# A change to a kernel

A Trainium2 kernel in raw Bass. Each change is traced through the code before it is run; then its result is given, and at the end why.

## The inputs

From the reference program:

~~~python
kernel_name = 'mk_sandwich_d1_jaxref_r8_7156fe'
_drawn_inputs = setup_inputs
def setup_inputs(seed: int=0):
    np.random.seed(seed)
    _w = jnp.asarray
    def _L0_attn_setup():
        import jax, jax.numpy as jnp
        import numpy as np
        N_EMBD = 128
        N_HEAD = 16
        HEAD_SIZE = 64
        LN_EPS = 0.001
        key = jax.random.key(seed)
        ks = jax.random.split(key, 7)
        B, S, D, H, E = (4, 256, N_EMBD, N_HEAD, HEAD_SIZE)
        x = jax.random.normal(ks[0], (B, S, D), dtype=jnp.float32)
        scale = 1.0 / np.sqrt(D)
        Wq = jax.random.normal(ks[1], (H, D, E), dtype=jnp.float32) * scale
        Wk = jax.random.normal(ks[2], (H, D, E), dtype=jnp.float32) * scale
        Wv = jax.random.normal(ks[3], (H, D, E), dtype=jnp.float32) * scale
        Wo = jax.random.normal(ks[4], (H * E, D), dtype=jnp.float32) * scale
        gamma = jnp.ones((D,), dtype=jnp.float32)
        beta = jnp.zeros((D,), dtype=jnp.float32)
        return {'x': x, 'Wq': Wq, 'Wk': Wk, 'Wv': Wv, 'Wo': Wo, 'gamma': gamma, 'beta': beta}
    _L0_attn_in = _L0_attn_setup()
    def _L0_ffn_setup():
        import jax, jax.numpy as jnp
        import numpy as np
        S, B, H, F, E, K = (256, 4, 128, 512, 8, 2)
        key = jax.random.key(seed)
        k1, k2, k3, k4 = jax.random.split(key, 4)
        scale_h = 1.0 / np.sqrt(H)
        scale_f = 1.0 / np.sqrt(F)
        return {'x': jax.random.normal(k1, (S, B, H), dtype=jnp.float32), 'router_w': jax.random.normal(k2, (H, E), dtype=jnp.float32) * scale_h, 'w1': jax.random.normal(k3, (E, H, F), dtype=jnp.float32) * scale_h, 'w2': jax.random.normal(k4, (E, F, H), dtype=jnp.float32) * scale_f}
    _L0_ffn_in = _L0_ffn_setup()
    _d = {'L0_attn_x': _L0_attn_in['x'], 'L0_attn_Wq': _L0_attn_in['Wq'], 'L0_attn_Wk': _L0_attn_in['Wk'], 'L0_attn_Wv': _L0_attn_in['Wv'], 'L0_attn_Wo': _L0_attn_in['Wo'], 'L0_attn_gamma': _L0_attn_in['gamma'], 'L0_attn_beta': _L0_attn_in['beta'], 'L0_ffn_router_w': _L0_ffn_in['router_w'], 'L0_ffn_w1': _L0_ffn_in['w1'], 'L0_ffn_w2': _L0_ffn_in['w2']}
    _x0 = _d['L0_attn_x']
    _d['L0_attn_x'] = jax.random.normal(jax.random.fold_in(jax.random.key(seed), 1), (16, 256, 128), dtype=_x0.dtype)
    del _x0
    return _d
def setup_inputs(seed=0):
    import zlib
    import numpy as np
    out = dict(_drawn_inputs(seed))
    spreads = {'L0_attn_gamma': (1.0, 0.2), 'L0_attn_beta': (0.0, 0.1)}
    factors = {}
    for name, (base, spread) in spreads.items():
        noise = np.random.default_rng([zlib.crc32(name.encode()), seed]).standard_normal(out[name].shape)
        drawn = base * np.exp(spread * noise) if base else spread * noise
        out[name] = jnp.asarray(drawn.astype(out[name].dtype))
    for name, factor in factors.items():
        out[name] = (out[name] * factor).astype(out[name].dtype)
    return out
~~~

## The kernel

This version passes the check below. Parts that the changes do not touch are left out, as marked.

~~~python
from contextlib import ExitStack
import concourse.bass as bass
from concourse import mybir
ALU = mybir.AluOpType
ACT = mybir.ActivationFunctionType
F32 = mybir.dt.float32
F32R = mybir.dt.float32r
BF16 = mybir.dt.bfloat16
U32 = mybir.dt.uint32
I32 = mybir.dt.int32
AX_X = mybir.AxisListType.X
P = 128
LN_EPS = 1e-5
ATT_EPS = 1e-3
MASKED = -3.0e38
def sandwich_kernel(nc, x, wq, wk, wv, wo, gamma, beta, router_w, w1, w2, out):
    B, S, D = x.shape
    H, _, E = wq.shape
    NE, _, F = w1.shape
    T = S // P
    NP = H // 2
    NF = F // P
    NT = B * T
    GT = 4
    NG = NT // GT
    N = NT * P
    K = 2
    CAP = N + P
    TILES = K * NT + NE
    RING = 8
    REC = D + 4
    C_ID, C_GATE = D, D + 1
    SPARE = NE + TILES - K * NT
    assert (D, E, T, NP, F) == (P, P // 2, 2, 8, 512) and NT % GT == 0 and TILES % RING == 0
    x_tiles = x.rearrange("b (t p) d -> b p t d", p=P)
    sent = nc.dram_tensor("sent_rows", ((NE + 1) * CAP, REC), F32, kind="Internal").ap()
    back = nc.dram_tensor("expert_rows", (K * N + SPARE * P, D), F32, kind="Internal").ap()
    back_groups = back[0:K * N, :].rearrange("(r g k p) d -> r g p k d", r=K, k=GT, p=P)
    out_groups = out.rearrange("b (t p) d -> p (b t) d", p=P).rearrange("p (g k) d -> g p k d", k=GT)
    with ExitStack() as ctx:
        def sb(name, shape, dt=F32):
            return ctx.enter_context(nc.sbuf_tensor(name, shape, dt))
        def bank(name):
            return ctx.enter_context(nc.psum_tensor(name, [P, 512], F32))
        sems = {}
        def sem(name):
            if name not in sems:
                sems[name] = ctx.enter_context(nc.semaphore(name))
            return sems[name]
# ... lines 50 to 99 left out
        xf = sb("xf", [P, T, D])
# ... lines 101 to 113 left out
        before = sb("before", [P, 2 * T * NE])
# ... lines 115 to 123 left out
        ones_bf = sb("ones_bf", [P, P], BF16)
        pad_rec = sb("pad_rec", [P, SPARE, REC])
        tile_no = sb("tile_no", [1, TILES])
        ones_row = sb("ones_row", [1, NE])
        cnt_f = sb("cnt_f", [1, NE])
        cnt_i = sb("cnt_i", [1, NE], I32)
        n_tiles = sb("n_tiles", [1, NE])
        ends = sb("ends", [1, NE])
        over, over_n = (prob[0:1, i].rearrange("a h c -> a (h c)")[:, 0:TILES * NE]
                        .rearrange("a (n e) -> a n e", e=NE) for i in range(2))
        tile_e = sb("tile_e", [1, TILES])
        tile_s = sb("tile_s", [1, TILES])
        tile_r = sb("tile_r", [1, TILES])
        expert_of = sb("expert_of", [1, TILES + RING], I32)
        row_of = sb("row_of", [1, TILES], I32)
        pad_row = sb("pad_row", [1, NE], I32)
        got = sb("got", [P, RING, REC])
        gT_hi = sb("gT_hi", [P, 2, P], F32R)
        gT_lo = sb("gT_lo", [P, 2, P], F32R)
        hid = sb("hid", [P, 2, F])
        hidT = sb("hidT", [P, F])
        yo = v_sb[:].rearrange("p t c -> p (t c)")[:, 0:RING * D].rearrange("p (k d) -> p k d", k=RING)
        zz = w1_in[:].rearrange("p e f -> p (e f)").rearrange("p (s r k d) -> p s r k d", s=4, r=K, k=GT)
        y_out = sb("y_out", [P, 2, GT, D])
        S1 = [bank("S1a"), bank("S1b")]
        S0, PT0, PT1, O, M, A = (bank(n) for n in ("S0", "PT0", "PT1", "O", "M", "A"))
        y_mm, y_sb = sem("y_mm"), sem("y_sb")
        s1_mm, s0_mm = sem("s1_mm"), sem("s0_mm")
        mx1, mx0, ex1, ex0 = sem("mx1"), sem("mx0"), sem("ex1"), sem("ex0")
        rc, nrm = sem("rc"), sem("nrm")
        t0_mm, t1_mm = sem("t0_mm"), sem("t1_mm")
        pt0_sb, pt1_sb = sem("pt0_sb"), sem("pt1_sb")
        pv_mm, o_sb = sem("pv_mm"), sem("o_sb")
        got_ld = [sem(f"got_ld{k}") for k in range(RING)]
        back_st = [sem(f"back_st{k}") for k in range(RING)]
        zz_ld = [sem(f"zz_ld{k}") for k in range(4)]
        out_st = [sem(f"out_st{k}") for k in range(2)]
        v_mm, v_done = sem("v_mm"), sem("v_done")
        block = ctx.enter_context(nc.Block())
        LAG = 2
        def over_batches(body):
            def run(eng):
                for b in range(LAG + 1):
                    body(b)
                with eng.Fori(LAG + 1, B - 1) as b:
                    body(b)
                for b in range(B - 1, B + LAG):
                    body(b)
            return run
        def there(b, back=0):
            return not isinstance(b, int) or 0 <= b - back < B
        def at(b, n, size):
            return slice(b * n, b * n + size) if isinstance(b, int) else bass.ds(b * n, size)
        @block.sync
        def _(sp):
# ... lines 179 to 190 left out
            sp.dma_start(w1_in[:], w1.rearrange("e d f -> d e f")).then_inc(sem("w1_ld"), 16)
            for e in range(NE):
                sp.dma_start(w2_sb[:, e], w2[e].rearrange("(c p) d -> p c d", p=P)).then_inc(sem("ffn_ld"), 16)
            sp.wait_ge(sem("pad_ok"), 1)
            sp.dma_start(sent[NE * CAP:NE * CAP + (SPARE - NE) * P, :].rearrange("(k p) c -> p k c", p=P),
                         pad_rec[:, NE:, :]).then_inc(sem("spare_st"), 16)
            def batch(b):
                if there(b, -1) and there(b):
                    sp.wait_ge(sem("xn_done"), b + 1)
                    sp.dma_start(x_in[:], x_tiles[b + 1]).then_inc(sem("x_in_ld"), 16)
                if there(b, 1):
                    if there(b, 2):
                        sp.wait_ge(sem("x1_done"), b - 1)
                    sp.dma_start(x_res[:], x_tiles[b - 1]).then_inc(sem("x_res_ld"), 16)
            over_batches(batch)(sp)
            sp.wait_ge(sem("pads_known"), 1)
            sp.wait_ge(sem("sent_st"), 16 * K * NT)
            for e in range(NE):
                row = sp.value_load(pad_row[0:1, e:e + 1], min_val=0, max_val=NE * CAP - P)
                sp.dma_start(sent[bass.ds(row, P), :], pad_rec[:, e, :]).then_inc(sem("pad_st"), 16)
            sp.wait_ge(sem("pad_st"), 16 * NE)
            sp.wait_ge(sem("spare_st"), 16)
            sp.wait_ge(sem("table_ok"), 1)
            def load_tiles(it, first):
                for k in range(RING):
                    if not first:
                        sp.wait_ge(back_st[k], 16 * it)
                    row = sp.value_load(row_of[0:1, at(it * RING + k, 1, 1)], min_val=0,
                                        max_val=NE * CAP + (SPARE - NE) * P)
                    sp.dma_start(got[:, k, :], sent[bass.ds(row, P), :]).then_inc(got_ld[k], 16)
            load_tiles(0, True)
            with sp.Fori(1, TILES // RING) as it:
                load_tiles(it, False)
            for k in range(RING):
                sp.wait_ge(back_st[k], 16 * (TILES // RING))
            def load_results(g):
                for r in range(K):
                    sp.dma_start(zz[:, g % 4, r], back_groups[r, g]).then_inc(zz_ld[g % 4], 16)
            for g in range(4):
                load_results(g)
            for g in range(NG):
                sp.wait_ge(sem("y_out_done"), g + 1)
                if g + 4 < NG:
                    load_results(g + 4)
                sp.dma_start(out_groups[g], y_out[:, g % 2]).then_inc(out_st[g % 2], 16)
# ... lines 236 to 238 left out
        def _(pe):
            mm = nc.tensor.matmul
            pe.wait_ge(sem("ident_ok"), 1)
            pe.wait_ge(sem("wqk_ld"), 32)
            for n, (src, banks) in enumerate(((wq_in, (S1[0], S1[1])), (wk_in, (S0, PT0)))):
                for c in range(NP):
                    last = nc.tensor.transpose(banks[c // 4][:, (c % 4) * P:(c % 4 + 1) * P],
# ... lines 246 to 248 left out
            for h in range(H):
                r = E * (h % 2)
                last = mm((PT1, O, M, A)[h % 2 * 2 + h // 8][:, (h // 2 % 4) * P:(h // 2 % 4 + 1) * P],
                          wqT[r:r + E, h // 2, :], wkT[r:r + E, h // 2, :], start=True, stop=True)
            last.then_inc(sem("m_mm"), 1)
            def product3(dst, a_hi, a_lo, b_hi, b_lo, start=True):
                mm(dst, a_hi, b_hi, start=start, stop=False, skip_group_check=True)
                mm(dst, a_hi, b_lo, start=False, stop=False, skip_group_check=True)
                return mm(dst, a_lo, b_hi, start=False, stop=True, skip_group_check=True)
            def x_transpose(b):
                pe.wait_ge(sem("xn_done"), b + 1)
                for t in range(T):
                    last = nc.tensor.transpose(M[:, t * P:(t + 1) * P], xn[:, t, :], ident[:])
                last.then_inc(sem("xt_mm"), 1)
            def y_proj(c):
                for k in range(2):
                    h = 2 * c + k
                    last = product3(M[:, k * S:(k + 1) * S], m_hi[:, h, :], m_lo[:, h, :],
                                    xt_hi[:], xt_lo[:], start=(k == 0))
                last.then_inc(y_mm, 1)
            def v_proj(t, half_of_heads):
                cols = slice(half_of_heads * 512, half_of_heads * 512 + 512)
                ts = slice(t * P, (t + 1) * P)
                product3(M[:, :], xt_hi[:, ts], xt_lo[:, ts], wv_hi[:, cols], wv_lo[:, cols]).then_inc(v_mm, 1)
            def scores(c):
                bk = S1[c % 2]
                for k in range(2):
                    mm(bk[:, k * S:(k + 1) * S], yq[:, k, P:S], xt[:], start=(k == 0), stop=False,
                       skip_group_check=True)
                for k in range(2):
                    last = mm(bk[:, k * S + P:(k + 1) * S], ident_bf[:], mask[:], start=False, stop=True,
                              skip_group_check=True)
                last.then_inc(s1_mm, 1)
            def scores0():
                for k in range(2):
                    mm(S0[:, k * P:(k + 1) * P], yq[:, k, 0:P], xt[:, 0:P], start=(k == 0), stop=False,
                       skip_group_check=True)
                for k in range(2):
                    last = mm(S0[:, k * P:(k + 1) * P], ident_bf[:], mask[:], start=False, stop=True,
                              skip_group_check=True)
                last.then_inc(s0_mm, 1)
            def pv(c):
                for t, src, cols in ((0, pT0, slice(0, S)), (1, pT1, slice(P, S))):
                    for k in range(2):
                        h = 2 * c + k
                        last = mm(O[k * E:(k + 1) * E, cols], v_sb[:, t, h * E:(h + 1) * E], src[:, k, :],
                                  start=(t == 0), stop=(t == 1), skip_group_check=True)
                last.then_inc(pv_mm, 1)
            def w_o(c):
                for t in range(T):
                    last = mm(A[:, t * D:(t + 1) * D], hT[:, t * P:(t + 1) * P], wo_sb[:, c, :],
                              start=(c == 0 and t == 0), stop=(c == NP - 1), skip_group_check=True)
                if c == NP - 1:
                    last.then_inc(sem("wo_mm"), 1)
            def p_transpose(par):
                for k in range(2):
                    nc.tensor.transpose(PT0[:, k * S:k * S + P], prob[:, par, k, 0:P], ident[:])
                    last = nc.tensor.transpose(PT0[:, k * S + P:(k + 1) * S], prob[:, par, k, P:2 * P], ident[:])
                last.then_inc(t0_mm, 1)
                for k in range(2):
                    last = nc.tensor.transpose(PT1[:, k * P:(k + 1) * P], prob[:, par, k, 2 * P:3 * P], ident[:])
                last.then_inc(t1_mm, 1)
# ... lines 311 to 327 left out
            def batch(b):
                for j in range(NP):
# ... lines 330 to 344 left out
                    if nxt2 and there(b):
                        if j in (0, 1, 2, 7) and not (first and j == 0):
                            pe.wait_ge(v_done, 4 * b + (5 if j == 7 else j + 2))
                        if j == 5 and there(b, -1):
                            pe.wait_ge(sem("xt_st"), b + 2)
# ... lines 350 to 388 left out
                    if router and j == 3:
                        pe.wait_ge(sem("xfT_sb"), b - 1)
                        for t in range(T):
                            last = mm(M[:, t * NE:(t + 1) * NE], xfT[:, t * P:(t + 1) * P], rw_sb[:],
                                      start=(t == 0), stop=True, skip_group_check=True)
                        last.then_inc(sem("logit_mm"), 1)
                    if there(b):
                        pe.wait_ge(nrm, p + 1)
                        if not (first and j == 0):
                            pe.wait_ge(pt0_sb, p)
                            pe.wait_ge(pt1_sb, p)
                    if there(b, 2) and j == 6:
                        if not there(b):
                            pe.wait_ge(pt1_sb, NP * B)
                            pe.wait_ge(sem("before_sb"), b - 2)
# ... lines 404 to 406 left out
            def rows_before(r):
                pe.wait_ge(sem("sel_ok"), r + 1)
                c = 2 * P
                groups = [(0, [(earlier, 0)]), (1, [(earlier, 1), (ones_bf, 0)]), (2, [(ones_bf, 0), (ones_bf, 1)])]
                for g, terms in groups:
                    for n, (lhs, t) in enumerate(terms):
                        last = mm(PT1[:, c + g * NE:c + (g + 1) * NE], lhs[:], sel_bf[:, t, :],
                                  start=(g == 0), stop=(n == len(terms) - 1), skip_group_check=True)
                last.then_inc(sem("before_mm"), 1)
            over_batches(batch)(pe)
            up_bank, out_bank = (S1[0], S1[1]), (O, M)
            w1h = w1_hi[:].rearrange("p e f -> p (e f)")
            w1l = w1_lo[:].rearrange("p e f -> p (e f)")
            w2f = w2_sb[:].rearrange("p e c d -> p (e c d)")
            assert F == NF * D
            pe.wait_ge(sem("w1_ok"), 1)
            pe.wait_ge(sem("ffn_ld"), 16 * (NE + 1))
            pe.wait_ge(sem("table_ok"), 1)
            def experts(it):
                return nc.values_load_multi_w_load_instructions(
                    expert_of[0:1, at(it, RING, RING + 1)], engines=[mybir.EngineType.PE], min_val=0,
                    max_val=(NE - 1) * F,
                    skip_runtime_bounds_check_because="the table's entries are clamped to the last expert")[1]
            def rows_T(n, k, it, first):
                pe.wait_ge(got_ld[k], 16 * (it + 1))
                if not first:
                    pe.wait_ge(sem("g_split"), n)
                nc.tensor.transpose(PT1[:, 0:P], got[:, k, 0:D], ident[:]).then_inc(sem("gT_mm"), 1)
            def up(n, k, e, first):
                pe.wait_ge(sem("g_split"), n + 1)
                if not first:
                    pe.wait_ge(sem("gelu"), n - 1)
                c = bass.ds(e, F)
                product3(up_bank[k % 2][:, :], gT_hi[:, k % 2, :], gT_lo[:, k % 2, :], w1h[:, c], w1l[:, c])\
                    .then_inc(sem("up_mm"), 1)
            def hidden_T(n, k, first):
                pe.wait_ge(sem("gelu"), n + 1)
                if not first:
                    pe.wait_ge(sem("hidT_sb"), n)
                for c in range(NF):
                    last = nc.tensor.transpose(PT0[:, c * P:(c + 1) * P], hid[:, k % 2, c * P:(c + 1) * P], ident[:])
                last.then_inc(sem("hidT_mm"), 1)
            def down(n, k, e, first):
                pe.wait_ge(sem("hidT_sb"), n + 1)
                if not first:
                    pe.wait_ge(sem("yo_done"), n - 1)
                w2_e = w2f[:, bass.ds(e, F)]
                for c in range(NF):
                    last = mm(out_bank[k % 2][:, 0:D], hidT[:, c * P:(c + 1) * P], w2_e[:, c * D:(c + 1) * D], start=(c == 0), stop=(c == NF - 1))
                last.then_inc(sem("out_mm"), 1)
            rows_T(0, 0, 0, True)
            rows_T(1, 1, 0, False)
            up(0, 0, experts(0)[0], True)
            def ring(it, first, last):
                e = experts(it)
                for k in range(RING):
                    n = it * RING + k
                    hidden_T(n, k, first and k == 0)
                    if not (last and k >= RING - 2):
                        rows_T(n + 2, (k + 2) % RING, it + (k + 2) // RING, False)
                    if not (last and k == RING - 1):
                        up(n + 1, (k + 1) % RING, e[k + 1], first and k == 0)
                    down(n, k, e[k], first and k < 2)
            ring(0, True, False)
            with pe.Fori(1, TILES // RING - 1) as it:
                ring(it, False, False)
            ring(TILES // RING - 1, False, True)
        @block.vector
        def _(dve):
            v = nc.vector
            def stats(kind, src, tiles, done):
                for t in range(tiles):
                    last = v.bn_stats(stat[kind][:, t, :], src[:, t, :])
                return last
            def moments(kind, tiles):
                for t in range(tiles):
                    last = v.bn_aggr(mv[kind][:, t, :], stat[kind][:, t, :])
                return last
            def normalise(kind, dst, src, tiles):
                for t in range(tiles):
                    last = v.tensor_scalar(dst[:, t, :], src[:, t, :], mv[kind][:, t, 0:1], rstd[kind][:, t:t + 1],
                                           ALU.subtract, ALU.mult)
                return last
            def layer_stats(kind, src, tiles, n):
                stats(kind, src, tiles, n)
                dve.drain()
                moments(kind, tiles).then_inc(sem(f"mv_{kind}"), 1)
            dve.wait_ge(sem("x_in_ld"), 16)
            layer_stats("x", x_in, T, 1)
            dve.wait_ge(sem("wT_mm"), 2)
            v.tensor_copy(wkT[:, 0:4, :], S0[:].rearrange("p (c d) -> p c d", c=4))
            v.tensor_copy(wkT[:, 4:8, :], PT0[:].rearrange("p (c d) -> p c d", c=4)).then_inc(sem("wT_sb"), 1)
            dve.wait_ge(sem("rstd_x"), 1)
            normalise("x", xn, x_in, T).then_inc(sem("xn_done"), 1)
# ... lines 501 to 513 left out
            def x_split(b):
                dve.wait_ge(sem("xt_st"), b + 1)
                v.tensor_copy(xt_hi[:], xt_st[:]).then_inc(sem("xt_h"), 1)
                dve.wait_ge(sem("xt_h"), b + 1)
                v.tensor_tensor(xt_lo[:], xt_st[:], xt_hi[:].bitcast(F32), ALU.subtract).then_inc(sem("xt_split"), 1)
            def maxima(p, par):
                dve.wait_ge(s1_mm, p + 1)
                v.tensor_reduce(nmax[:, par, 0:2], S1[par][:].rearrange("p (k t) -> p k t", k=2), AX_X, ALU.max,
                                negate=True).then_inc(mx1, 1)
                dve.wait_ge(s0_mm, p + 1)
                v.tensor_reduce(nmax[:, par, 2:4], S0[:, 0:2 * P].rearrange("p (k t) -> p k t", k=2), AX_X, ALU.max,
                                negate=True).then_inc(mx0, 1)
            x_split(0)
            dve.wait_ge(sem("xt_split"), 1)
            v.tensor_copy(xt[:], xt_st[:]).then_inc(sem("xt_ok"), 1)
            maxima(0, 0)
            def batch(b):
                for j in range(NP):
                    p = NP * b + j
                    par = j % 2
                    if there(b):
# ... lines 535 to 537 left out
                        for k in range(2):
                            v.tensor_scalar(prob[:, par, k, P:3 * P], prob[:, par, k, P:3 * P],
                                            rden[:, par, k:k + 1], None, ALU.mult)
                            q = v.tensor_scalar(prob[:, par, k, 0:P], prob[:, par, k, 0:P],
                                                rden[:, par, 2 + k:3 + k], None, ALU.mult)
                        q.then_inc(nrm, 1)
                        if j < NP - 1 or there(b, -1):
                            maxima(p + 1, (j + 1) % 2)
                    if there(b, 1):
# ... lines 547 to 560 left out
                        dve.wait_ge(t1_mm, p + 1)
                        v.tensor_copy(pT1[:], PT1[:, 0:2 * P].rearrange("p (k s) -> p k s", k=2)).then_inc(pt1_sb, 1)
            def over_e(a):
                return a.unsqueeze(2).broadcast_to([P, T, NE])
            def router(r, j):
                if j == 0:
                    rows = x1[:, at(r, T, T), :]
                    dve.wait_ge(sem("x1_done"), r + 1)
                    for t in range(T):
                        v.bn_stats(stat["f"][:, t, :], rows[:, t, :])
                    dve.drain()
                    moments("f", T).then_inc(sem("mv_f"), 1)
                if j == 1:
                    rows = x1[:, at(r, T, T), :]
                    dve.wait_ge(sem("rstd_f"), r + 1)
                    for t in range(T):
                        q = v.tensor_scalar(xf[:, t, :], rows[:, t, :], mv["f"][:, t, 0:1],
                                            rstd["f"][:, t:t + 1], ALU.subtract, ALU.mult)
                    q.then_inc(sem("xf_done"), 1)
                if j == 3:
                    logits = M[:, 0:T * NE].rearrange("p (t e) -> p t e", t=T)
                    dve.wait_ge(sem("logit_mm"), r + 1)
                    v.tensor_reduce(rmax[:], logits, AX_X, ALU.max)
                    dve.drain()
                    v.tensor_tensor(lg[:], logits, over_e(rmax[:]), ALU.subtract).then_inc(sem("lg_done"), 1)
                if j == 4:
                    dve.wait_ge(sem("rexp"), r + 1)
                    v.tensor_reduce(rsum[:], ex[:], AX_X, ALU.add)
                    dve.drain()
                    v.reciprocal(rrs[:], rsum[:])
                    dve.drain()
                    v.tensor_tensor(pr[:], ex[:], over_e(rrs[:]), ALU.mult)
                    dve.drain()
                    for t in range(T):
                        v.max(top[:, t, :], pr[:, t, :])
                    dve.drain()
                    for t in range(T):
                        v.max_index(topi[:, t, :], top[:, t, :], pr[:, t, :])
                    if not (isinstance(r, int) and r == 0):
                        dve.wait_ge(sem("sent_st"), 16 * K * T * r)
                    for k in range(K):
                        v.tensor_copy(rec[k][:, :, C_GATE], top[:, :, k])
                        v.tensor_copy(rec[k][:, :, C_ID].bitcast(I32), ids[:, k, :])
                if j == 5:
                    dve.drain()
                    v.tensor_copy(topf[:], topi[:])
                    v.tensor_scalar(ids[:], ids[:], float(S), None, ALU.add)
                    dve.drain()
                    for k in range(K):
# ... lines 610 to 612 left out
            def dispatch(r):
                dve.drain()
                v.tensor_tensor(place[:], before[:, 0:T * NE].rearrange("p (t e) -> p t e", t=T),
                                base[:].unsqueeze(1).broadcast_to([P, T, NE]), ALU.add)
                dve.drain()
                v.tensor_tensor(base[:], base[:], before[:, T * NE:(T + 1) * NE], ALU.add)
                for k in range(K):
                    v.tensor_tensor(picked[:, k], place[:], sel[k][:], ALU.mult)
                dve.drain()
                v.tensor_reduce(slot_f[:], picked[:], AX_X, ALU.add)
                dve.drain()
                v.tensor_copy(slot[:], slot_f[:]).then_inc(sem("slot_ok"), 1)
# ... lines 625 to 637 left out
            def tail(b, j):
                if j == 1:
                    dve.wait_ge(sem("wo_mm"), b + 1)
                    v.tensor_tensor(att[:], xn_res[:], A[:, 0:T * D].rearrange("p (t d) -> p t d", t=T), ALU.add)\
                        .then_inc(sem("att_done"), 1)
                    dve.wait_ge(sem("att_done"), b + 1)
                    layer_stats("a", att, T, b + 1)
                if j == 2:
                    dve.wait_ge(sem("rstd_a"), b + 1)
                    normalise("a", z1, att, T).then_inc(sem("z1_done"), 1)
                if j == 4:
                    dve.wait_ge(sem("z2_done"), b + 1)
                    layer_stats("z", z2, T, b + 1)
                if j == 6:
                    dve.wait_ge(sem("rstd_z"), b + 1)
                    normalise("z", z3, z2, T).then_inc(sem("z3_done"), 1)
# ... lines 654 to 656 left out
            def over_tiles(a):
                return a.unsqueeze(1).broadcast_to([1, TILES, NE])
            dve.drain()
            v.tensor_copy(pad_row[:], base[0:1, :]).then_inc(sem("pads_known"), 1)
            v.tensor_tensor(cnt_f[:], base[0:1, :], base0[0:1, :], ALU.subtract)
            dve.drain()
            v.tensor_scalar(cnt_i[:], cnt_f[:], float(P - 1), None, ALU.add)
            dve.drain()
            v.tensor_scalar(cnt_i[:], cnt_i[:], P.bit_length() - 1, None, ALU.logical_shift_right)
            dve.drain()
            v.tensor_copy(n_tiles[:], cnt_i[:])
            dve.drain()
            v.tensor_tensor_scan(ends[:], ones_row[:], n_tiles[:], 0.0, ALU.mult, ALU.add)
            dve.drain()
            v.tensor_tensor(over, over_tiles(ends[:]), tile_no[:].unsqueeze(2).broadcast_to([1, TILES, NE]),
                            ALU.is_le)
            dve.drain()
            v.tensor_reduce(tile_e[:], over, AX_X, ALU.add)
            v.tensor_tensor(over_n, over, over_tiles(n_tiles[:]), ALU.mult)
            dve.drain()
            v.tensor_reduce(tile_s[:], over_n, AX_X, ALU.add)
            v.memset(expert_of[:], 0)
            dve.drain()
            v.tensor_scalar(expert_of[:, 0:TILES], tile_e[:], float(NE - 1), float(F), ALU.min, ALU.mult)
            dve.drain()
            v.tensor_tensor(tile_s[:], tile_no[:], tile_s[:], ALU.subtract)
            v.tensor_scalar(tile_e[:], tile_e[:], float(CAP), None, ALU.mult)
            dve.drain()
            v.tensor_scalar(tile_s[:], tile_s[:], float(P), None, ALU.mult)
            dve.drain()
            v.tensor_tensor(tile_r[:], tile_s[:], tile_e[:], ALU.add)
            dve.drain()
            v.tensor_copy(row_of[:], tile_r[:]).then_inc(sem("table_ok"), 1)
            def split_rows(n, k):
                dve.wait_ge(sem("gT_mm"), n + 1)
                v.tensor_copy(gT_hi[:, k % 2, :], PT1[:, 0:P]).then_inc(sem("g_h"), 1)
                dve.wait_ge(sem("g_h"), n + 1)
                v.tensor_tensor(gT_lo[:, k % 2, :], PT1[:, 0:P], gT_hi[:, k % 2, :].bitcast(F32), ALU.subtract)\
                    .then_inc(sem("g_split"), 1)
            split_rows(0, 0)
            split_rows(1, 1)
            def ring(n0, last):
                for k in range(RING):
                    dve.wait_ge(sem("hidT_mm"), n0 + k + 1)
                    v.tensor_copy(hidT[:], PT0[:]).then_inc(sem("hidT_sb"), 1)
                    if not (last and k >= RING - 2):
                        if isinstance(n0, int) and n0 == 0 and k == 0:
                            dve.wait_ge(sem("up_mm"), 1)
                        split_rows(n0 + k + 2, k)
            ring(0, False)
            with dve.Fori(1, TILES // RING - 1) as it:
                ring(it * RING, False)
            ring(TILES - RING, True)
            for g in range(NG + 1):
                if g < NG:
                    z = zz[:, g % 4]
                    o = f"o{g % 2}"
                    dve.wait_ge(zz_ld[g % 4], 16 * K * (g // 4 + 1))
                    v.tensor_tensor(z[:, 0], z[:, 0], z[:, 1], ALU.add)
                    dve.drain()
# ... lines 717 to 724 left out
                if g >= 1:
# ... lines 726 to 729 left out
                    for t in range(GT):
                        q = v.tensor_scalar(z[:, 0, t, :], z[:, 0, t, :], mv[o][:, t, 0:1], rstd[o][:, t:t + 1],
                                            ALU.subtract, ALU.mult)
                    q.then_inc(sem("zn_done"), 1)
        @block.scalar
        def _(act):
            a = nc.scalar
            act.wait_ge(sem("wT_mm"), 1)
            a.activation(wqT[:, 0:4, :], S1[0][:].rearrange("p (c d) -> p c d", c=4), ACT.Copy)
            a.activation(wqT[:, 4:8, :], S1[1][:].rearrange("p (c d) -> p c d", c=4), ACT.Copy)\
                .then_inc(sem("wT_sb"), 1)
            def xt_copy(b):
                act.wait_ge(sem("xt_mm"), b + 1)
                a.activation(xt_st[:], M[:, 0:S], ACT.Copy).then_inc(sem("xt_st"), 1)
            def y_copy(p):
                act.wait_ge(y_mm, p + 1)
                a.activation(yq[:], M[:].rearrange("p (k s) -> p k s", k=2), ACT.Copy).then_inc(y_sb, 1)
            def exps(p, par):
                act.wait_ge(mx1, p + 1)
                for k in range(2):
                    q = a.activation(prob[:, par, k, P:3 * P], S1[par][:, k * S:(k + 1) * S], ACT.Exp,
                                     bias=nmax[:, par, k:k + 1], accum_out=den[:, par, k:k + 1])
                q.then_inc(ex1, 1)
                act.wait_ge(mx0, p + 1)
                for k in range(2):
                    q = a.activation(prob[:, par, k, 0:P], S0[:, k * P:(k + 1) * P], ACT.Exp,
                                     bias=nmax[:, par, 2 + k:3 + k], accum_out=den[:, par, 2 + k:3 + k])
                q.then_inc(ex0, 1)
            def v_copy(n, t, half_of_heads):
                act.wait_ge(v_mm, n)
                a.activation(v_sb[:, t, half_of_heads * 512:half_of_heads * 512 + 512], M[:], ACT.Copy)\
                    .then_inc(v_done, 1)
            def o_copy(p):
                act.wait_ge(pv_mm, p + 1)
                a.activation(hT[:], O[:, 0:S], ACT.Copy).then_inc(o_sb, 1)
            xt_copy(0)
            y_copy(0)
            v_copy(1, 0, 0)
            v_copy(2, 1, 0)
            act.wait_ge(s0_mm, 1)
            y_copy(1)
            exps(0, 0)
            def batch(b):
                for j in range(NP):
                    p = NP * b + j
                    first = isinstance(b, int) and b == 0
                    if there(b):
                        if j < NP - 2 or there(b, -1):
                            y_copy(p + 2)
                        if j < NP - 1 or there(b, -1):
                            if not (first and j == 0):
                                act.wait_ge(t1_mm, p)
                            exps(p + 1, (j + 1) % 2)
                    if (there(b) and not (first and j == 0)) or (j == 0 and there(b, 1)):
                        o_copy(p - 1)
                    if there(b):
                        if there(b, -1) and j == 4:
                            act.wait_ge(sem("xt_ok"), b + 1)
                            xt_copy(b + 1)
                        if j in (0, 1):
# ... lines 790 to 792 left out
                    if there(b, 2):
                        if j == 2:
                            act.wait_ge(sem("xfT_mm"), b - 1)
                            a.activation(xfT[:], M[:, 0:S], ACT.Copy).then_inc(sem("xfT_sb"), 1)
                        if j == 3:
                            act.wait_ge(sem("lg_done"), b - 1)
                            a.activation(ex[:], lg[:], ACT.Exp).then_inc(sem("rexp"), 1)
                        if j == 5:
                            if there(b, 3):
                                act.wait_ge(sem("sent_st"), 16 * K * T * (b - 2))
                            for k in range(K):
                                q = a.activation(rec[k][:, :, 0:D], xf[:], ACT.Copy)
                            q.then_inc(sem("rec_ok"), 1)
                    if there(b):
                        act.wait_ge(t0_mm, p + 1)
                        a.activation(pT0[:], PT0[:].rearrange("p (k s) -> p k s", k=2), ACT.Copy)\
                            .then_inc(pt0_sb, 1)
            over_batches(batch)(act)
            def gelu(n, k, first):
                act.wait_ge(sem("up_mm"), n + 1)
                if not first:
                    act.wait_ge(sem("hidT_mm"), n - 1)
                a.activation(hid[:, k % 2, :], S1[k % 2][:], ACT.Gelu_apprx_tanh).then_inc(sem("gelu"), 1)
            def ring(it, first, last):
                for k in range(RING):
                    n = it * RING + k
                    if not (last and k == RING - 1):
                        gelu(n + 1, (k + 1) % RING, first and k == 0)
                    act.wait_ge(sem("out_mm"), n + 1)
                    if not first:
                        act.wait_ge(back_st[k], 16 * it)
                    a.activation(yo[:, k, :], (O, M)[k % 2][:, 0:D], ACT.Copy, scale=got[:, k, C_GATE:C_GATE + 1])\
                        .then_inc(sem("yo_done"), 1)
            gelu(0, 0, True)
            ring(0, True, False)
            with act.Fori(1, TILES // RING - 1) as it:
                ring(it, False, False)
            ring(TILES // RING - 1, False, True)
        @block.gpsimd
        def _(pool):
            q = nc.gpsimd
            q.memset(ident[:], 0.0)
            q.memset(half[:], -0.5)
            q.memset(ln_eps[:], LN_EPS)
            q.memset(att_eps[:], ATT_EPS)
            q.memset(mask[:], 0.0).then_inc(sem("p_set"), 1)
            pool.wait_ge(sem("p_set"), 1)
            q.affine_select(out=ident[:], in_=ident[:], compare_op=ALU.not_equal, fill=1.0, base=0,
                            pattern=[[-1, P]], channel_multiplier=1).then_inc(sem("ident_ok"), 1)
            pool.wait_ge(sem("ident_ok"), 1)
            q.tensor_copy(ident_bf[:], ident[:])
# ... lines 844 to 847 left out
            q.memset(ones_row[:], 1.0)
            q.memset(pad_rec[:], 0.0)
            for r in rec:
                q.memset(r[:], 0.0)
            q.iota(iota_e[:], pattern=[[0, T], [1, NE]], base=0, channel_multiplier=0,
                   allow_small_or_imprecise_dtypes=True)
            q.iota(ids[:], pattern=[[N, K], [P, T]], base=0, channel_multiplier=1,
                   allow_small_or_imprecise_dtypes=True)
            q.iota(base0[:], pattern=[[CAP, NE]], base=0, channel_multiplier=0,
                   allow_small_or_imprecise_dtypes=True)
            q.iota(tile_no[:], pattern=[[1, TILES]], base=0, channel_multiplier=0,
                   allow_small_or_imprecise_dtypes=True).then_inc(sem("iota_ok"), 1)
            pool.wait_ge(sem("iota_ok"), 1)
            q.affine_select(out=earlier[:], in_=earlier[:], compare_op=ALU.is_gt, fill=0.0, base=0,
                            pattern=[[1, P]], channel_multiplier=-1).then_inc(sem("consts_ok"), 1)
            q.iota(pad_rec[:, :, C_ID].bitcast(I32), pattern=[[P, SPARE]], base=K * N, channel_multiplier=1)\
                .then_inc(sem("pad_ok"), 1)
            def inverse_root(kind, tiles, eps, n):
                pool.wait_ge(sem(f"mv_{kind}"), n)
                q.tensor_tensor(ve[kind][:, 0:tiles], mv[kind][:, 0:tiles, 1], eps[:, 0:tiles], ALU.add)\
                    .then_inc(sem(f"ve_{kind}"), 1)
                pool.wait_ge(sem(f"ve_{kind}"), n)
                q.tensor_tensor(rstd[kind][:, 0:tiles], ve[kind][:, 0:tiles], half[:, 0:tiles], ALU.pow)\
                    .then_inc(sem(f"rstd_{kind}"), 1)
# ... lines 872 to 879 left out
            def tail(b):
                inverse_root("a", T, att_eps, b + 1)
                if not (isinstance(b, int) and b == B - 1):
                    q.tensor_copy(xn_res[:], xn[:]).then_inc(sem("xn_kept"), 1)
                pool.wait_ge(sem("z1_done"), b + 1)
                q.tensor_tensor(z2[:], z1[:], gamma_t[:], ALU.mult).then_inc(sem("z_g"), 1)
                pool.wait_ge(sem("z_g"), b + 1)
                q.tensor_tensor(z2[:], z2[:], beta_t[:], ALU.add).then_inc(sem("z2_done"), 1)
            def tail_end(b):
                inverse_root("z", T, ln_eps, b + 1)
                pool.wait_ge(sem("z3_done"), b + 1)
                pool.wait_ge(sem("x_res_ld"), 16 * b + 16)
                q.tensor_tensor(x1[:, at(b, T, T), :], x_res[:], z3[:], ALU.add).then_inc(sem("x1_done"), 1)
            def send(r):
                pool.wait_ge(sem("slot_ok"), r + 1)
                pool.wait_ge(sem("rec_ok"), r + 1)
                q.sem_inc(sem("send_turn"), 1)
                for k in range(K):
                    for t in range(T):
                        q.indirect_dma_start(sent, bass.IndirectOffsetOnAxis(ap=slot[:, k, t:t + 1], axis=0),
                                             rec[k][:, t, :], None).then_inc(sem("sent_st"), 16)
            def batch(b):
                if there(b) and there(b, -1):
                    inverse_root("x", T, ln_eps, b + 2)
                if there(b, 2):
                    inverse_root("f", T, ln_eps, b - 1)
                if there(b, 1):
                    tail(b - 1)
                    tail_end(b - 1)
                if there(b, 2):
                    send(b - 2)
            over_batches(batch)(pool)
            def store(n, k):
                pool.wait_ge(sem("yo_done"), n + 1)
                q.sem_inc(sem("store_turn"), 1)
                q.indirect_dma_start(back, bass.IndirectOffsetOnAxis(ap=got[:, k, C_ID:C_ID + 1].bitcast(I32), axis=0),
                                     yo[:, k, :], None).then_inc(back_st[k], 16)
            with pool.Fori(0, TILES // RING) as it:
                for k in range(RING):
                    store(it * RING + k, k)
            for g in range(NG + 1):
                if g < NG:
                    o = f"o{g % 2}"
                    pool.wait_ge(sem("mv_o"), g + 1)
                    q.tensor_tensor(ve[o][:], mv[o][:, :, 1], ln_eps[:], ALU.add).then_inc(sem("ve_o"), 1)
# ... lines 925 to 933 left out
_INS = ["L0_attn_x", "L0_attn_Wq", "L0_attn_Wk", "L0_attn_Wv", "L0_attn_Wo", "L0_attn_gamma", "L0_attn_beta",
        "L0_ffn_router_w", "L0_ffn_w1", "L0_ffn_w2"]
def kernel(**inputs):
    import numpy as np
    import concourse.bacc as bacc
    from concourse.bass_utils import run_bass_kernel_spmd
    nc = bacc.Bacc("TRN2", target_bir_lowering=False, num_devices=1)
    arrays, args = {}, []
    for name in _INS:
        a = np.ascontiguousarray(inputs[name])
        arrays[name] = a
        args.append(nc.dram_tensor(name, a.shape, mybir.dt.from_np(a.dtype), kind="ExternalInput").ap())
    out = nc.dram_tensor("out", arrays["L0_attn_x"].shape, F32, kind="ExternalOutput").ap()
# ... lines 947 to 950 left out
~~~

## The check

Each version is built for the chip and then run in the instruction-level simulator with its race detector on. The run must end, and the outputs must be finite and agree with the reference within bounds. A version can fail by a data race, a semaphore race, a deadlock, NaN or inf, wrong values, a read of memory that it has not written, or a refusal by the build. The simulator fills memory that was never written with NaN and refuses most reads of bytes that still belong to an earlier tile. The race detector takes semaphore waits and drains, with what follows from them, as order. Queue order serves between TensorE's matmuls and transposes, except in the row-tile case below; on another engine it does not order a compute instruction's write after an earlier compute instruction's read, whatever the distance. It also counts as data races, when nothing orders them, two engines on one PSUM bank and 32-partition quadrant, reads included; two matmuls from different row tiles of one tiling mode into one bank and quadrant; and two Pool instructions in which different Q7 cores both read or both write the same 16 partitions, the cores being counted from each operand's start partition. A wait on an engine's compute instruction covers its earlier compute instructions. Most reads of SBUF or PSUM bytes last written under another tensor's name are refused, padding included.

## Change 1, to the kernel above

~~~diff
--- before.py
+++ after.py
@@ -141,7 +141,7 @@
         gT_hi = sb("gT_hi", [P, 2, P], F32R)
         gT_lo = sb("gT_lo", [P, 2, P], F32R)
         hid = sb("hid", [P, 2, F])
-        hidT = sb("hidT", [P, F])
+        hidT = sb("hidT", [P, 2, F])
         yo = v_sb[:].rearrange("p t c -> p (t c)")[:, 0:RING * D].rearrange("p (k d) -> p k d", k=RING)
         zz = w1_in[:].rearrange("p e f -> p (e f)").rearrange("p (s r k d) -> p s r k d", s=4, r=K, k=GT)
         y_out = sb("y_out", [P, 2, GT, D])
@@ -203,21 +203,25 @@
                         sp.wait_ge(sem("x1_done"), b - 1)
                     sp.dma_start(x_res[:], x_tiles[b - 1]).then_inc(sem("x_res_ld"), 16)
             over_batches(batch)(sp)
+            def table_values(row, largest, why):
+                return nc.values_load_multi_w_load_instructions(
+                    row, engines=[mybir.EngineType.SP], min_val=0, max_val=largest,
+                    skip_runtime_bounds_check_because=why)[1]
             sp.wait_ge(sem("pads_known"), 1)
+            rows = table_values(pad_row[0:1, :], NE * CAP - P, "an expert gets N rows at most, its region has CAP")
+            for e in range(NE):
+                sp.dma_start(sent[bass.ds(rows[e], P), :], pad_rec[:, e, :]).then_inc(sem("pad_st"), 16)
             sp.wait_ge(sem("sent_st"), 16 * K * NT)
-            for e in range(NE):
-                row = sp.value_load(pad_row[0:1, e:e + 1], min_val=0, max_val=NE * CAP - P)
-                sp.dma_start(sent[bass.ds(row, P), :], pad_rec[:, e, :]).then_inc(sem("pad_st"), 16)
             sp.wait_ge(sem("pad_st"), 16 * NE)
             sp.wait_ge(sem("spare_st"), 16)
             sp.wait_ge(sem("table_ok"), 1)
             def load_tiles(it, first):
+                rows = table_values(row_of[0:1, at(it, RING, RING)], NE * CAP + (SPARE - NE) * P,
+                                    "a tile's rows are in its expert's region or the spare tiles after the last")
                 for k in range(RING):
                     if not first:
                         sp.wait_ge(back_st[k], 16 * it)
-                    row = sp.value_load(row_of[0:1, at(it * RING + k, 1, 1)], min_val=0,
-                                        max_val=NE * CAP + (SPARE - NE) * P)
-                    sp.dma_start(got[:, k, :], sent[bass.ds(row, P), :]).then_inc(got_ld[k], 16)
+                    sp.dma_start(got[:, k, :], sent[bass.ds(rows[k], P), :]).then_inc(got_ld[k], 16)
             load_tiles(0, True)
             with sp.Fori(1, TILES // RING) as it:
                 load_tiles(it, False)
@@ -424,7 +428,7 @@
             pe.wait_ge(sem("table_ok"), 1)
             def experts(it):
                 return nc.values_load_multi_w_load_instructions(
-                    expert_of[0:1, at(it, RING, RING + 1)], engines=[mybir.EngineType.PE], min_val=0,
+                    expert_of[0:1, at(it, RING, RING + 2)], engines=[mybir.EngineType.PE], min_val=0,
                     max_val=(NE - 1) * F,
                     skip_runtime_bounds_check_because="the table's entries are clamped to the last expert")[1]
             def rows_T(n, k, it, first):
@@ -452,21 +456,24 @@
                     pe.wait_ge(sem("yo_done"), n - 1)
                 w2_e = w2f[:, bass.ds(e, F)]
                 for c in range(NF):
-                    last = mm(out_bank[k % 2][:, 0:D], hidT[:, c * P:(c + 1) * P], w2_e[:, c * D:(c + 1) * D], start=(c == 0), stop=(c == NF - 1))
+                    last = mm(out_bank[k % 2][:, 0:D], hidT[:, k % 2, c * P:(c + 1) * P], w2_e[:, c * D:(c + 1) * D], start=(c == 0), stop=(c == NF - 1))
                 last.then_inc(sem("out_mm"), 1)
             rows_T(0, 0, 0, True)
             rows_T(1, 1, 0, False)
-            up(0, 0, experts(0)[0], True)
+            up(0, 0, experts(0)[1], True)
             def ring(it, first, last):
                 e = experts(it)
                 for k in range(RING):
                     n = it * RING + k
                     hidden_T(n, k, first and k == 0)
+                    if not (last and k == RING - 1):
+                        up(n + 1, (k + 1) % RING, e[k + 2], first and k == 0)
                     if not (last and k >= RING - 2):
                         rows_T(n + 2, (k + 2) % RING, it + (k + 2) // RING, False)
-                    if not (last and k == RING - 1):
-                        up(n + 1, (k + 1) % RING, e[k + 1], first and k == 0)
-                    down(n, k, e[k], first and k < 2)
+                    if not (first and k == 0):
+                        down(n - 1, (k - 1) % RING, e[k], first and k <= 2)
+                if last:
+                    down(n, k, e[k + 1], False)
             ring(0, True, False)
             with pe.Fori(1, TILES // RING - 1) as it:
                 ring(it, False, False)
@@ -573,6 +580,8 @@
                 if j == 1:
                     rows = x1[:, at(r, T, T), :]
                     dve.wait_ge(sem("rstd_f"), r + 1)
+                    if not (isinstance(r, int) and r == 0):
+                        dve.wait_ge(sem("rec_ok"), r)
                     for t in range(T):
                         q = v.tensor_scalar(xf[:, t, :], rows[:, t, :], mv["f"][:, t, 0:1],
                                             rstd["f"][:, t:t + 1], ALU.subtract, ALU.mult)
@@ -677,7 +686,7 @@
             v.tensor_reduce(tile_s[:], over_n, AX_X, ALU.add)
             v.memset(expert_of[:], 0)
             dve.drain()
-            v.tensor_scalar(expert_of[:, 0:TILES], tile_e[:], float(NE - 1), float(F), ALU.min, ALU.mult)
+            v.tensor_scalar(expert_of[:, 1:TILES + 1], tile_e[:], float(NE - 1), float(F), ALU.min, ALU.mult)
             dve.drain()
             v.tensor_tensor(tile_s[:], tile_no[:], tile_s[:], ALU.subtract)
             v.tensor_scalar(tile_e[:], tile_e[:], float(CAP), None, ALU.mult)
@@ -698,7 +707,9 @@
             def ring(n0, last):
                 for k in range(RING):
                     dve.wait_ge(sem("hidT_mm"), n0 + k + 1)
-                    v.tensor_copy(hidT[:], PT0[:]).then_inc(sem("hidT_sb"), 1)
+                    if not (isinstance(n0, int) and n0 == 0 and k < 2):
+                        dve.wait_ge(sem("out_mm"), n0 + k - 1)
+                    v.tensor_copy(hidT[:, k % 2, :], PT0[:]).then_inc(sem("hidT_sb"), 1)
                     if not (last and k >= RING - 2):
                         if isinstance(n0, int) and n0 == 0 and k == 0:
                             dve.wait_ge(sem("up_mm"), 1)
@@ -813,19 +824,25 @@
                 if not first:
                     act.wait_ge(sem("hidT_mm"), n - 1)
                 a.activation(hid[:, k % 2, :], S1[k % 2][:], ACT.Gelu_apprx_tanh).then_inc(sem("gelu"), 1)
+            def gated(n, k, first, it, step):
+                act.wait_ge(sem("out_mm"), n + 1)
+                if not first:
+                    act.wait_ge(back_st[k], 16 * (it if step > 0 else it - 1))
+                a.activation(yo[:, k, :], (O, M)[k % 2][:, 0:D], ACT.Copy, scale=got[:, k, C_GATE:C_GATE + 1])\
+                    .then_inc(sem("yo_done"), 1)
             def ring(it, first, last):
                 for k in range(RING):
                     n = it * RING + k
                     if not (last and k == RING - 1):
                         gelu(n + 1, (k + 1) % RING, first and k == 0)
-                    act.wait_ge(sem("out_mm"), n + 1)
-                    if not first:
-                        act.wait_ge(back_st[k], 16 * it)
-                    a.activation(yo[:, k, :], (O, M)[k % 2][:, 0:D], ACT.Copy, scale=got[:, k, C_GATE:C_GATE + 1])\
-                        .then_inc(sem("yo_done"), 1)
+                    if not (first and k == 0):
+                        gated(n - 1, (k - 1) % RING, first or (isinstance(it, int) and it == 1 and k == 0), it, k)
+                if last:
+                    gated(n, k, False, it, k + 1)
             gelu(0, 0, True)
             ring(0, True, False)
-            with act.Fori(1, TILES // RING - 1) as it:
+            ring(1, False, False)
+            with act.Fori(2, TILES // RING - 1) as it:
                 ring(it, False, False)
             ring(TILES // RING - 1, False, True)
         @block.gpsimd
@@ -906,7 +923,9 @@
                 if there(b, 1):
                     tail(b - 1)
                     tail_end(b - 1)
-                if there(b, 2):
+                if isinstance(b, int) and b == B + 1:
+                    send(b - 3)
+                if there(b, 2) and not (isinstance(b, int) and b == B):
                     send(b - 2)
             over_batches(batch)(pool)
             def store(n, k):
~~~

### Trace

1. Hunks in order.
- `hidT` becomes `[P, 2, F]`, 2 KiB more per partition.
- SP: `table_values` loads several registers at once; the pad DMAs move ahead of the `sent_st` wait; `load_tiles` reads 8 rows per ring.
- PE: `experts` reads 10 entries; `down` reads `hidT[:, k % 2]`; the order becomes hidden_T(n), up(n+1), rows_T(n+2), down(n-1), with a final `down`.
- DVE: `rec_ok` wait before `xf`; `expert_of` is written at 1..TILES; an `out_mm` wait before the two-slot `hidT` copy.
- ACT: `gated` lags by one tile; ring 1 is peeled.
- Pool: send(B-2) moves from batch B to B+1.

2. Constants: B=16, T=2, NT=32, N=4096, CAP=4224, NE=8, TILES=72, nine rings, SPARE=16. Lines 50 to 99 are left out, so no SBUF total can be formed; growth is 2 KiB.

3. Is the table shifted consistently? Entry n+1 holds tile n. `up(0)` takes `[1]`, tile 0. In ring `it`, `e[k+2]` is entry n+2, tile n+1, as `up(n+1)` needs. `down(n-1)` takes `e[k]`, entry n, tile n-1. At it=1, k=0, `e[0]` is entry 8, tile 7. The last `down(71)` takes `e[8]`, entry 72, tile 71. The largest slice is 64..73 of 80 entries; `memset(expert_of)` fills the rest, with a drain before the shifted write. Indices close.

4. `load_tiles`: slice `it*8 .. it*8+8`, last 64..71 of 72. `table_ok` precedes the loads and `row_of` never changes again. Each DMA still waits `back_st[k] >= 16*it` before overwriting `got[:, k]`. Closed.

5. Can pad DMAs race with scatters still in flight? `pad_row` copies `base` after a drain and SP waits `pads_known`. Expert e's scatters fill e*CAP to base[e]-1; the pad fills base[e] to base[e]+127. A token gives an expert at most one row, so base[e] is at most e*CAP+4096 and the pad ends within CAP. Bytes are disjoint. Would a scatter be charged with all of `sent`? The scatters of one `send` are unordered with one another in the passing version and write the same tensor, so whole-tensor charging would already report them. All reads of `sent` still follow `sent_st` at 16*64, `pad_st` and `spare_st`. `pad_rec` is ready through the earlier `pad_ok` wait. Closed, with a little doubt about how the detector treats indirect ranges.

6. PE ring, n=0: hidden_T(0) waits gelu 1; up(1) waits g_split 2; rows_T(2) waits g_split 2; no down. n=1: hidden_T(1) waits gelu 2 and hidT_sb 1; up(2) waits g_split 3 and gelu 1; rows_T(3); down(0) waits hidT_sb 1. n=2: down(1), `first and k <= 2` true. n=3: down(2) waits yo_done 1, covering gated(0), which read bank O. In general down(n-1) waits yo_done n-2, covering gated(n-3), the same bank's reader. Banks S1 are guarded by gelu n in up(n+1); PT0 by hidT_sb n; PT1 by g_split n+2. Closed.

7. Does DVE overwrite `gT` under `up`? split_rows(n+2) writes the slot up(n) reads. It waits gT_mm n+3, from rows_T(n+2), issued after up(n). The Trainium skill's TensorE page says matmuls complete in program order, so up(n) is finished. Closed.

8. `hidT`: copy(n) writes slot n%2, read before by down(n-2). The wait `out_mm >= n0 + k - 1`, that is n-1, covers downs 0 to n-2. It is skipped only for n=0 and 1. down(n) reads `k % 2` of its own tile, passed as (k-1)%8; at k=0 that is 7, slot 1, and tile 7 was copied to slot 1. Closed.

9. ACT `gated`: tile m in ring r needs `back_st` at 16*r before reusing `yo[:, k]`. For k>0 the value is 16*it, right. For k=0 the tile is number 7 of ring it-1, value 16*(it-1), right. At it=1, k=0 it belongs to ring 0 and the wait is skipped, right. The final call has step 8, giving 16*8. The Fori starts at 2 after `ring(1, ...)`, so nothing is missed or repeated. Each wait precedes the `yo_done` that permits the next increment of that `back_st[k]`, so no later increment can meet it. `got`'s gate was loaded: out_mm follows rows_T, which waited `got_ld[k]`.

10. Deadlock over the ring? ACT iteration n: gelu(n+1) needs up(n+1), then gated(n-1) needs down(n-1). PE iteration n: hidden_T(n) needs gelu(n), from ACT iteration n-1; down(n-1) needs copy(n-1) and gated(n-3). DVE copy(n) needs hidden_T(n) and down(n-2), issued one PE iteration earlier. DVE split(n+2) needs rows_T(n+2), before which PE needs split(n+1), not split(n+2). Every edge points backward. Across rings, rows_T(8) at n=6 needs store(0), hence gated(0) in ACT iteration 1. At n=70 and 71 no rows_T remains; at n=71 down(70) and down(71) follow, and gated(70), gated(71) match. No cycle.

11. New `rec_ok` wait: router(r) j=1 waits rec_ok r, produced by ACT at batch r+1, j=5. ACT there waits sends through r-2. For r=15 this is ACT batch 16, waiting 64*14, sends 0 to 13; send(13) stays in Pool batch 15. It is satisfied, and it protects `xf` from overwrite before ACT's copies.

12. Deferred send: Pool batch 16 does inverse_root("f", 15) and tail(15). Batch 17 first waits mv_f 16, produced by DVE router(15) j=0, which needs x1_done 16 and no send(14). Then send(14) waits slot_ok 15 and rec_ok 15, both from batch-16 work: PE issues `rows_before(14)` there. DVE router(15) j=4 waits sent_st 64*15, including send(14), before rewriting `rec` fields; slot is rewritten later by dispatch(15). ACT waits the same 64*15 before copying `rec`. send(15) waits slot_ok 16, behind that DVE wait, so no increment overtakes it. B=16 makes batch 16 and 17 static, so the `isinstance` tests fire; b=2 to 15 send as before. No send is lost or doubled. The left-out parts of batch, router and kernel are not judged, nor any waiter on `send_turn`.

13. Operands: `tensor_copy` moves PT0's 512 fp32 columns into a 512-wide slot; DVE may read PSUM. SP's multi-load uses the call PE already uses. PE holds ten values instead of nine, SP eight; a register limit is not stated by the Trainium skill.

14. Weighing: every lagged index matches its wait. The riskiest new access is the `hidT` slot rewrite, closed by `dve.wait_ge(sem("out_mm"), n0 + k - 1)`; next come the early pad DMAs, closed by disjoint rows. Residual doubt lies in detector treatment of indirect writes and in register use. The forecast is a pass.

Verdict before the run: it passes the check (chance of passing: 84 in 100).

### Result

The version passed the check.

## Why change 1 passed

A near version failed with a data race:

~~~text
RaceCondition: Single-core race (core 0)
WRITE(xf) without proper synchronization with prior op READ(xf) which is Activation instruction #1038, but this WRITE is only synchronized with Activation instructions through #1036.
Prior Instruction I-5381 : ACT Activation out=[dt.float32@rec1_set:[[264, 128], [132, 2], [1, 128]]] in=[dt.float32@xf_set:[[256, 128], [1, 256]], 0, 1, 0] func=ActivationFunctionType.Copy  update:S[rec_ok]++1
[cut]
~~~

From that version to this one:

~~~diff
--- before.py
+++ after.py
@@ -581,4 +581,6 @@
                     rows = x1[:, at(r, T, T), :]
                     dve.wait_ge(sem("rstd_f"), r + 1)
+                    if not (isinstance(r, int) and r == 0):
+                        dve.wait_ge(sem("rec_ok"), r)
                     for t in range(T):
                         q = v.tensor_scalar(xf[:, t, :], rows[:, t, :], mv["f"][:, t, 0:1],
~~~

The easiest place to break was `xf` in the last router round. In the kernel before the change, Pool ran `send(14)` in batch 16, with `pool.wait_ge(sem("rec_ok"), r + 1)` at 15. Only later, in batch 17, did it run the `inverse_root("f", ...)` that raises `rstd_f` to 16. DVE's wait on `rstd_f` therefore also covered ACT's copies out of `xf` for round 14.

The change moves `send(14)` into batch 17, behind that `inverse_root`. So `rstd_f` at 16 no longer carries `rec_ok` 15, and DVE could rewrite `xf` for round 15 while ACT still reads it. The added `dve.wait_ge(sem("rec_ok"), r)` waits for 15 directly; the copies that raise it follow only sends 0 to 13, so it closes no cycle.

The near version differs by that wait alone. Its message names WRITE(xf) against the ACT copy from `xf` into `rec1` that carries `rec_ok`, with DVE synchronized only through #1036 while the read is #1038. That the round is 15 is derived from the code; the message prints no round. The rule is from the check as stated, and the message applies it: a write on one engine needs a wait that covers another engine's earlier read.

On a chip. No chip run of this version is shown, and a pass in the simulator leaves that open.

The trace in hindsight. The forecast was right. Steps 11 and 12 decided it: the `rec_ok` wait can be met, and the moved `send(14)` neither deadlocks nor lets `rec` be rewritten early. Step 11 says the wait "protects `xf` from overwrite" but never finds that moving the send removed the older cover through `rstd_f`, and step 14 ranks the `hidT` slot first instead. The pass settles, for this checker, the doubts over early pad DMAs beside indirect scatters (step 5) and register use (step 13). Step 12 rests partly on left-out lines: where `rows_before` and `dispatch` are called is not printed.

To carry over. When a block holding a wait is moved later on its queue, list the semaphores that queue raises between the old and new place, and check each consumer that got the moved wait's order through them.
